# A change to a kernel

A Trainium2 kernel in raw Bass. Each change is traced through the code before it is run; then its result is given, and at the end why.

## The kernel

This version passes the check below. Parts that the changes do not touch are left out, as marked.

~~~python
from contextlib import ExitStack
import numpy as np
import concourse.bass as bass
from concourse import mybir
F32 = mybir.dt.float32
I32 = mybir.dt.int32
BF16 = mybir.dt.bfloat16
ALU = mybir.AluOpType
ACT = mybir.ActivationFunctionType
AX = mybir.AxisListType
P = 128
DEPTH = 4
TPG = 4
# ... lines 14 to 16 left out
        self.eng, self.sem, self.n, self.i, self.per = eng, sem, 0, None, 0
    def value(self):
        return self.n if self.i is None else self.i * self.per + (self.n - self.start * self.per)
    def link(self, ins):
        ins.then_inc(self.sem, 1)
        self.n += 1
        self.eng.wait_ge(self.sem, self.value())
    def enter(self, i, per, start=0):
        self.i, self.per, self.at, self.start = i, per, self.n, start
# ... lines 26 to 28 left out
def build(nc, a, out):
    N, D = a["x"].shape
    E = a["src"].shape[0]
    NT = -(-N // P)
    LAST = N - (NT - 1) * P
    EP = next(p for p in range(P, 0, -1) if E % p == 0)
    EC = E // EP
    H, _, O = a["L0_gnn_Ws"].shape
    R = a["L1_gnn_rel_emb"].shape[0]
    NE, _, FH = a["L0_ffn_w1"].shape
    FF = a["L1_ffn_w1"].shape[1]
    KD = D // P
    MT = (2 * N + NE * (P - 1)) // P
# ... lines 42 to 47 left out
    CH = 5
    NCH = NT // CH
# ... lines 50 to 59 left out
    def sb(name, shape, dt=F32, c=ctx):
        return c.enter_context(nc.sbuf_tensor(name, shape, dt))
# ... lines 62 to 64 left out
    def sem(name):
        phase_sems.append(nc.alloc_semaphore(name=name))
        return phase_sems[-1]
# ... lines 68 to 71 left out
    X = sb("X", [P, NT, D])
# ... lines 73 to 75 left out
    slot_row = sb("slot_row", [P, 2, MT], I32)
    unit_tile = [sb(f"unit_tile{l}", [P, 512 // TPUS[l]], I32) for l in range(2)]
    ident = sb("ident", [P, P])
    ident_b = sb("ident_b", [P, P], BF16)
    own = [sb(f"own{l}", [P, NT, h, 3], BF16) for l, h in enumerate((H, 1))]
    own_f = [sb(f"own_f{l}", [P, 2, NT, h]) for l, h in enumerate((H, 1))]
    iota = sb("iota", [P, R])
    ones = sb("ones", [P, P])
# ... lines 84 to 89 stand in the diff
    def hold(eng, name):
        eng.sem_inc(turn[name], 1)
    def ring(G, depth):
        def pipeline(eng, ahead, behind, step, beside=None, turns=0, beside2=None, turns2=0):
            for s in range(-ahead, depth):
                step(s, None)
            if beside:
                with eng.Fori(1, 1 + turns) as q:
# ... lines 98 to 110 left out
        def locate(s, dyn, shift):
            if dyn is None:
                g = s + shift
                return None if g < 0 or g >= G else (g, g // depth, g % depth)
            q, r = dyn
            return q * depth + (r + shift), q + (r + shift) // depth, (r + shift) % depth
        def back(eng, s, g, n, per=1, extra=0):
            if not isinstance(g, int) or g - n >= 0:
                eng.wait_ge(s, (g - n + 1) * per + extra)
        return pipeline, locate, back
    by_tiles = ring(NT, CH)
    def bank(eng, s, at):
        t, q, r = at
        by_tiles[2](eng, s, t, next(n for n in range(1, CH + 1) if (r - n) % CH % 2 == r % 2))
    def split_own(link, l):
        v = nc.vector
        value, rest = own_f[l][:, 0, :, :], own_f[l][:, 1, :, :]
        link(v.tensor_copy(own[l][:, :, :, 0], value))
# ... lines 129 to 134 stand in the diff
            ins = nc.vector.bn_stats(sixes[:, at, :].rearrange("p a s -> p (a s)"),
                                     X[:, at, :].rearrange("p a d -> p (a d)"))
        return ins
    class Dense:
        def __init__(self, tag, c, width):
            self.width, self.leaving = width, None
            self.pipeline, self.locate, self.back = by_tiles
            self.xn = sb(tag + "_xn", [P, CH, D], c=c)
            self.xT = sb(tag + "_xT", [P, CH, KD, P], c=c)
            self.psT = ps(tag + "_psT", [P, 2, 512], c)
            self.psF = ps(tag + "_psF", [P, 2, 512], c)
# ... lines 146 to 155 stand in the diff
            link(v.tensor_tensor(gap, even_mean, odd_mean, ALU.subtract))
# ... lines 157 to 165 stand in the diff
            var = norm_of[:, 2, bass.ds(t0, n)]
            nc.scalar.activation(var, var, ACT.Sqrt, bias=eps[:, :], scale=1.0 / D).then_inc(self.std, 1)
        def normalised(self, dst, t):
            return nc.vector.tensor_scalar(dst, X[:, bass.ds(t, 1), :].rearrange("p a d -> p (a d)"),
                                           norm_of[:, 0, bass.ds(t, 1)], norm_of[:, 3, bass.ds(t, 1)],
                                           ALU.subtract, ALU.mult)
        def norm(self, dve, at):
            t, q, r = at
            self.back(dve, self.turned, t, CH)
# ... lines 175 to 180 stand in the diff
            bank(pe, self.copied, at)
            for j in range(KD):
                ins = pe.transpose(self.psT[:, r % 2, j * P:(j + 1) * P], self.xn[:, r, j * P:(j + 1) * P],
                                   ident[:, :])
            ins.then_inc(self.turned, 1)
        def copy(self, act, at):
            t, q, r = at
            act.wait_ge(self.turned, t + 1)
            self.back(act, self.product, t, CH)
# ... lines 190 to 220 left out
    class Sort:
        def __init__(self, tag, c, rows, cols, buckets, unit, units, oh=None, run=None, psum=None):
# ... lines 223 to 236 left out
        def vector(self, dve, link, bucket, tile_of_unit, where, parts, placed):
# ... lines 238 to 269 left out
            for u in range(0, self.units, n):
                m = min(n, self.units - u)
                part = view[:, 0:B * m].rearrange("p (u b) -> p u b", b=B)
# ... lines 273 to 276 left out
    CB = 25
    NBLK = EC // CB
    NB = NT + 1
    CK = 8
    PIECE = 4096
    COLS = 4 * CK
    ROWS = -(-(EP * CB + NT * 2 * (CK - 1)) // COLS)
    SROWS = ROWS + -ROWS % 16
    KC = COLS // CK
    TILES = 4 * P
# ... lines 287 to 289 left out
    GROUPS = [-(-n * u // TPG) for n, u in zip(UNITS, TPUS)]
    ST = [g * TPG for g in GROUPS]
    UNITS_L = [s // u for s, u in zip(ST, TPUS)]
    FIELDS = (2, 2)
    KINDS = (1, 2)
    assert max(ST) <= TILES
    NUM = 10 * NBLK * NB + NBLK * KC * NB
# ... lines 297 to 300 left out
    unumber = sb("unumber", [P, 4])
    COPIES = (2, 1)
    rec_d = [[dram(f"records{l}_{i}", (CHUNKS + NBLK * SROWS * KC, CK * FIELDS[l]), F32) for i in range(COPIES[l])]
             for l in range(2)]
    seg = [sb(f"seg{l}", [P, ST[l]]) for l in range(2)]
    other = [sb(f"other{l}", [P, ST[l]], I32) for l in range(2)]
# ... lines 307 to 312 left out
    def span(flat, at, n, *shape):
        names = " ".join("abcd"[:len(shape)])
        return flat[0:shape[0] if n is None else n, at:at + int(np.prod(shape))]\
            .rearrange(f"p ({names}) -> p {names}", **dict(zip("abcd", shape)))
    class EdgeSort:
        def __init__(self, l, hot, run, field, tot):
            self.l, self.tpu, self.nf = l, TPUS[l], FIELDS[l]
            self.hot, self.run = (m[0:EP, :].rearrange("p (k b c) -> p k b c", k=NBLK, b=NB) for m in (hot, run))
            self.flat_hot, self.flat_run = hot, run
            self.field, self.tot, self.planes = field, tot, None
        def keep_places(self, c):
            tag = f"s{self.l}_"
            self.base = sb(tag + "base", [EP, NBLK, NB], c=c)
            self.pos = sb(tag + "pos", [EP, 3, EC], I32, c=c)
            self.chunk = sb(tag + "chunk", [P, NBLK, KC], I32, c=c)
            self.small = sb(tag + "small", [P, 6, NB], c=c)
            self.smalli = sb(tag + "smalli", [P, 2, NB], I32, c=c)
            self.chunkf = sb(tag + "chunkf", [P, NBLK, KC], c=c)
            self.unitf = sb(tag + "unitf", [P, 4], c=c)
        def count_signals(self):
# ... lines 333 to 338 left out
        def keep_moves(self):
            tag = f"s{self.l}_"
            self.marked, self.put, self.kept, self.landed, self.merged, self.turned = (
                sem(tag + n) for n in ("marked", "put", "kept", "landed", "merged", "turned"))
            self.scattered = [sem(tag + f"scattered{i}") for i in range(COPIES[self.l])]
            self.rowed, self.row_stored = sem(tag + "rowed"), sem(tag + "row_stored")
        def buckets(self, link, keyi, keyb, key):
            v = nc.vector
            link(v.tensor_scalar(keyi[:, :], key, P.bit_length() - 1, None, ALU.arith_shift_right))
            link(v.tensor_copy(keyb[:, :], keyi[:, :]))
# ... lines 349 to 354 left out
        def pack(self, link, keyi, key, other):
            v = nc.vector
            link(v.tensor_scalar(keyi[:, :], key, P - 1, None, ALU.bitwise_and))
            link(v.tensor_scalar(self.field[:, :, 0], keyi[:, :], 1.0, float(PIECE), ALU.add, ALU.mult))
            link(v.tensor_tensor(self.field[:, :, 0], self.field[:, :, 0], other, ALU.add))
        def runs(self, link):
            v = nc.vector
            n = NB * CB
# ... lines 363 to 368 left out
        def totals_of_runs(self):
            v = nc.vector
            end = self.run[:, :, :, CB - 1]
            v.tensor_copy(self.tot[:, :, 0:1], end[:, :, 0:1])
            return v.tensor_tensor(self.tot[:, :, 1:], end[:, :, 1:], end[:, :, 0:NB - 1], ALU.subtract)
        def count(self, pe, total, earlier):
            flat = self.tot[:, :, :].rearrange("p k b -> p (k b)")
            pe.matmul(total[:, 0:NBLK * NB], ones_b[0:EP, :], flat, start=True, stop=True)
            pe.matmul(earlier[0:EP, 0:NBLK * NB], before_b[0:EP, 0:EP], flat, start=True, stop=True)\
                .then_inc(self.counted, 1)
        def views(self, work):
            nn = NBLK * NB
            flat = [work[:, j * nn:(j + 1) * nn] for j in range(8)]
            numi = [work[:, j * nn:(j + 1) * nn].bitcast(I32) for j in (8, 9)]
            within = work[:, 10 * nn:NUM].rearrange("p (k j b) -> p k j b", k=NBLK, j=KC)
            def by_block(m):
                return m.rearrange("p (k b) -> p k b", k=NBLK)
            def by_bucket(m):
                return m.rearrange("p (b k) -> p b k", k=NBLK)
            return flat, numi, within, by_block, by_bucket
        def starts(self, link, work, total, earlier):
            v = nc.vector
            nn = NBLK * NB
            flat, numi, within, by_block, by_bucket = self.views(work)
            size, run, start = (by_block(flat[j]) for j in range(3))
            ahead = by_bucket(flat[7])
            link(v.tensor_copy(by_bucket(flat[4]), by_block(total[:, 0:nn]).rearrange("p k b -> p b k")))
            link(v.tensor_tensor_scan(flat[5], flat[4], flat[4], 0.0, ALU.add, ALU.max))
            link(v.tensor_tensor(flat[6], flat[5], flat[4], ALU.subtract))
            link(v.tensor_tensor(ahead, by_bucket(flat[6]),
                                 by_bucket(flat[6])[:, :, 0:1].to_broadcast([P, NB, NBLK]), ALU.subtract))
            link(v.scalar_tensor_tensor(numi[0], flat[7], float(CK - 1), flat[4], ALU.add, ALU.add))
            link(v.tensor_scalar(numi[1], numi[0], CK.bit_length() - 1, None, ALU.arith_shift_right))
            link(v.tensor_copy(flat[5], numi[1]))
            link(v.tensor_copy(numi[0], flat[7]))
# ... lines 404 to 418 left out
        def units(self, link, work):
            v = nc.vector
            flat, numi, within, by_block, by_bucket = self.views(work)
            s, si = self.small, self.smalli
            per = self.tpu * P // CK
            link(v.tensor_scalar(si[:, 0, :], by_bucket(flat[5])[:, :, NBLK - 1], float(per - 1), None, ALU.add))
            link(v.tensor_scalar(si[:, 1, :], si[:, 0, :], per.bit_length() - 1, None, ALU.arith_shift_right))
            link(v.tensor_copy(s[:, 2, :], si[:, 1, :]))
            link(v.tensor_tensor_scan(s[:, 3, :], s[:, 2, :], s[:, 2, :], 0.0, ALU.add, ALU.max))
            link(v.tensor_tensor(s[:, 4, :], s[:, 3, :], s[:, 2, :], ALU.subtract))
            link(v.tensor_scalar(s[:, 5, :], s[:, 4, :], float(per), None, ALU.mult))
        def chunks(self, link, work):
            v, s = nc.vector, self.small
            flat, numi, within, by_block, by_bucket = self.views(work)
            start = by_block(flat[2])
            moved = by_bucket(flat[6])
            link(v.tensor_tensor(moved, moved, s[:, 5, :].unsqueeze(2).to_broadcast([P, NB, NBLK]), ALU.add))
            delta, step = by_block(flat[7]), by_block(flat[5])
            link(v.tensor_tensor(delta, moved.rearrange("p b k -> p k b"), start, ALU.subtract))
            link(v.tensor_copy(delta[:, :, NT], dump[:, :]))
            link(v.tensor_copy(flat[5], flat[7]))
            link(v.tensor_tensor(step[:, :, 1:], delta[:, :, 1:], delta[:, :, 0:NT], ALU.subtract))
            full = [P, NBLK, KC, NB]
            link(v.tensor_tensor(within, quad[:, :].unsqueeze(1).unsqueeze(3).to_broadcast(full),
                                 start.unsqueeze(2).to_broadcast(full), ALU.is_ge))
            link(v.tensor_tensor(within, within, step.unsqueeze(2).to_broadcast(full), ALU.mult))
            link(v.tensor_reduce(self.chunkf[:, :, :], within, AX.X, ALU.add))
            v.tensor_tensor(self.chunk[:, :, :], self.chunkf[:, :, :],
                            quad[:, :].unsqueeze(1).to_broadcast([P, NBLK, KC]), ALU.add).then_inc(self.addressed, 1)
        def unit_starts(self, link, work):
            v, s = nc.vector, self.small
            within = self.views(work)[2]
            nu = 4 // self.tpu
            few = [P, nu, NT]
            link(v.tensor_tensor(within[:, 0, 0:nu, 0:NT], unumber[:, 0:nu].unsqueeze(2).to_broadcast(few),
                                 s[:, 4, 0:NT].unsqueeze(1).to_broadcast(few), ALU.is_ge))
            link(v.tensor_reduce(self.unitf[:, 0:nu], within[:, 0, 0:nu, 0:NT], AX.X, ALU.add))
            v.tensor_scalar(self.unitf[:, 0:nu], self.unitf[:, 0:nu], -1.0, None, ALU.add).then_inc(self.unit_ready, 1)
        def select(self, link, k, n, chosen, hot=None):
            v = nc.vector
            at, blocks = slice(k * CB, (k + n) * CB), slice(k, k + n)
            full = [EP, n, NB, CB]
            picked = chosen[:, 0:n, :, :]
            link(v.tensor_tensor(picked, self.run[:, blocks, :, :], self.base[:, blocks, :].unsqueeze(3).to_broadcast(full),
                                 ALU.add))
            if hot is None:
                link(v.tensor_tensor(picked, picked, self.hot[:, blocks, :, :], ALU.mult))
            else:
                runs = self.flat_run[0:EP, k * NB * CB:(k + 1) * NB * CB]
                steps = hot.rearrange("p b c -> p (b c)")
                v.tensor_copy(steps[:, 0:1], runs[:, 0:1])
                link(v.tensor_tensor(steps[:, 1:], runs[:, 1:], runs[:, 0:NB * CB - 1], ALU.subtract))
                link(v.tensor_tensor(picked, picked, hot.unsqueeze(1), ALU.mult))
            link(v.tensor_reduce(self.pos[:, 0, at].rearrange("p (k c) -> p k c", c=CB),
                                 picked.rearrange("p k b c -> p k c b"), AX.X, ALU.max))
            v.tensor_scalar(self.pos[:, 1, at], self.pos[:, 0, at], COLS.bit_length() - 1, None,
# ... lines 475 to 485 left out
        def mark(self, dve, link, k, rows, cols, moved):
# ... lines 487 to 489 left out
            if k >= bufs:
                dve.wait_ge(self.put, k - bufs + 1)
# ... lines 492 to 501 left out
            v.tensor_tensor(moved[:, k % bufs, :, :, :], cols[:, :, :].unsqueeze(2).to_broadcast(full),
                            source[:, at, :].unsqueeze(3).to_broadcast(full), ALU.mult).then_inc(self.marked, 1)
        def place(self, pe, k, rows, moved, psum):
# ... lines 505 to 512 left out
            ins.then_inc(self.put, 1)
        def keep(self, act, k, psum, ordered):
            act.wait_ge(self.put, k + 1)
# ... lines 516 to 518 left out
        def keep_planes(self, dve, k, psum, ordered):
            v = nc.vector
            dve.wait_ge(self.put, k + 1)
            plane = psum[0:ROWS, 0:4 * COLS].rearrange("p (f c) -> p c f", f=4)
            v.tensor_reduce(ordered[0:ROWS, k, :, 0], plane[:, :, 0:3], AX.X, ALU.add)
            v.tensor_copy(ordered[0:ROWS, k, :, 1], plane[:, :, 3]).then_inc(self.kept, 1)
        def scatter(self, pool, k, ordered):
            pool.wait_ge(self.kept, k + 1)
            n = COPIES[self.l]
            if k >= n:
                pool.wait_ge(self.scattered[k % n], 16 * KC * (k // n))
# ... lines 530 to 534 left out
        def load(self, sp, copies):
            n = COPIES[self.l]
            for i, lines in enumerate(copies):
                sp.wait_ge(self.scattered[i], 16 * KC * -(-(NBLK - i) // n))
                sp.dma_start(lines, rec_d[self.l][i][0:CHUNKS, :].rearrange("(g p c) w -> p g (c w)", p=P, c=P // CK))\
                    .then_inc(self.landed, 16)
        def merge(self, dve, copies):
            dve.wait_ge(self.landed, 16 * len(copies))
            nc.vector.tensor_tensor(copies[0], copies[0], copies[1], ALU.add).then_inc(self.merged, 1)
# ... lines 544 to 548 left out
        def turn(self, pe, lines, banks):
            self.whole(pe)
            pe.wait_ge(self.kept, NBLK)
            for f in range(self.nf):
# ... lines 553 to 555 left out
                ins.then_inc(self.turned, 1)
        def unpack(self, dve, link, banks, key, other, rest):
            v = nc.vector
            n = key.shape[1]
            dve.wait_ge(self.turned, 1)
# ... lines 561 to 564 left out
            for f, plane in enumerate(rest):
                dve.wait_ge(self.turned, f + 2)
                link(v.tensor_copy(plane, banks[f + 1][:, 0:n]))
        def number_rows(self, dve, link, lines, rowi, rowb):
            v = nc.vector
            self.whole(dve)
            field = lines[:, :, :].rearrange("p g (e f) -> p g e f", f=self.nf)
            link(v.tensor_copy(rowi, field[:, :, :, 0]))
            link(v.tensor_scalar(rowi, rowi, PIECE.bit_length() - 1, None, ALU.arith_shift_right))
            ins = v.tensor_scalar(rowb[:, :, 0, :], rowi, -1.0, None, ALU.add)
            if KINDS[self.l] > 1:
                ins = v.tensor_copy(rowb[:, :, 1, :], field[:, :, :, 1])
            ins.then_inc(self.rowed, 1)
        def store_rows(self, sp, rowb):
            sp.wait_ge(self.rowed, 1)
            sp.dma_start(seg_d[self.l].rearrange("(g p) w -> p g w", p=P),
                         rowb[:, :, :, :].rearrange("p g k e -> p g (k e)")).then_inc(self.row_stored, 16)
            sp.wait_ge(self.row_stored, 16)
        def turn_units(self, pe, psum):
            pe.wait_ge(self.unit_ready, 1)
            for j in range(4 // self.tpu):
                ins = pe.matmul(psum[:, j * P:(j + 1) * P], self.unitf[:, j:j + 1].to_broadcast([P, P]), ident[:, :],
                                start=True, stop=True)
            ins.then_inc(self.unit_turned, 1)
        def keep_units(self, dve, psum):
            dve.wait_ge(self.unit_turned, 1)
            n = 512 // self.tpu
            nc.vector.tensor_copy(unit_tile[self.l][:, :], psum[:, 0:n]).then_inc(self.unit_kept, 1)
    segi = sb("segi", [P, max(ST)], I32)
    c1 = ctx.enter_context(ExitStack())
    hot_run = sb("hot_run", [P, 2, NBLK * NB * CB], BF16, c=c1)
    flat_hot, flat_run = hot_run[:, 0, :], hot_run[:, 1, :]
    es1 = EdgeSort(1, flat_hot, flat_run, sb("field1", [EP, EC, FIELDS[1]], c=c1),
                   sb("tot1", [EP, NBLK, NB], BF16, c=c1))
    keyb1 = sb("keyb1", [EP, EC], BF16, c=c1)
    with ExitStack() as c:
        raw = sb("raw", [EP, 3, EC], I32, c=c)
        elem = sb("elem", [EP, EC], c=c)
        psS = ps("sort_ps", [P, 3, 512], c)
        es = EdgeSort(0, flat_hot, flat_run, sb("field0", [EP, EC, FIELDS[0]], c=c),
                      sb("tot0", [EP, NBLK, NB], BF16, c=c))
        es.keep_places(c)
        es.count_signals()
        es.start_signals()
        es.keep_moves()
# ... lines 610 to 615 stand in the diff
        chosen = sb("chosen", [EP, 2, NB, CB], c=c)
        ordered = sb("ordered0", [P, NBLK, COLS, FIELDS[0]], c=c)
        lines = sb("lines0", [P, TILES // P, P * FIELDS[0]], c=c)
        lines_b = span(work, 0, P, TILES // P, P * FIELDS[0])
# ... lines 620 to 629 stand in the diff
        awb = sb("awb", [P, H, 2 * O + 1], c=c)
        biasrow = sb("biasrow", [P, W0], c=c)
        awprod = sb("awprod", [P, H, O], c=c)
        frow = sb("frow", [P, CH, A0], c=c)
        wloaded, wready, fready, fstored = sem("wloaded"), sem("wready"), sem("fready"), [sem(f"fst{r}") for r in range(CH)]
        with nc.Block() as block:
# ... lines 636 to 642 stand in the diff
                for j in range(KD):
                    sp.dma_start(wcat[:, j, 0:D].rearrange("p (h o) -> p h o", h=H),
                                 a["L0_gnn_Ws"][:, j * P:(j + 1) * P, :].rearrange("h p o -> p h o"))\
                        .then_inc(wloaded, 16)
                sp.dma_start(awb[:, :, :].rearrange("p h o -> p (h o)"),
                             a["L0_gnn_aw"].rearrange("h o -> (h o)").partition_broadcast(P)).then_inc(wloaded, 16)
                sp.dma_start(biasrow[:, 0:D],
                             a["L0_gnn_bs"].rearrange("h o -> (h o)").partition_broadcast(P)).then_inc(wloaded, 16)
                sp.dma_start(X[:, 0:NT - 1, :], a["x"][0:(NT - 1) * P, :].rearrange("(t p) d -> p t d", p=P))\
                    .then_inc(xloaded, 16)
                sp.wait_ge(zeroed, 1)
                sp.dma_start(X[0:LAST, NT - 1, :], a["x"][(NT - 1) * P:N, :]).then_inc(xloaded, 16)
                sp.wait_ge(blank_set, 2)
                for l in range(2):
                    for m in rec_d[l]:
                        sp.dma_start(m[0:CHUNKS, :].rearrange("(p t) w -> p (t w)", p=P),
                                     blank[:, 0:CHUNKS // P * CK * FIELDS[l]]).then_inc(blanked, 16)
                def store(s, dyn):
                    t, q, r = dn.locate(s, dyn, 0)
# ... lines 662 to 669 stand in the diff
            @block.gpsimd
            def _(pool):
                g = nc.gpsimd
                g.memset(ones_b[:, :], 1.0).then_inc(consts, 1)
                g.memset(ident[:, :], 0.0).then_inc(consts, 1)
                g.memset(before[:, :], 1.0).then_inc(consts, 1)
                g.memset(ones[:, :], 1.0).then_inc(consts, 1)
                g.memset(eps[:, :], 1e-5).then_inc(consts, 1)
                g.memset(padrow[:, :], 0.0).then_inc(consts, 1)
                g.iota(iota[:, :], [[1, R]], base=0, channel_multiplier=0,
                       allow_small_or_imprecise_dtypes=True).then_inc(consts, 1)
                g.iota(quad[:, :], [[1, KC]], base=0, channel_multiplier=KC,
                       allow_small_or_imprecise_dtypes=True).then_inc(consts, 1)
                g.iota(dump[:, :], [[SROWS * KC, NBLK]], base=CHUNKS, channel_multiplier=0,
                       allow_small_or_imprecise_dtypes=True).then_inc(consts, 1)
                g.iota(unumber[:, :], [[P, 4]], base=0, channel_multiplier=1,
                       allow_small_or_imprecise_dtypes=True).then_inc(consts, 1)
                pool.wait_ge(consts, 10)
                g.affine_select(out=ident[:, :], in_=ident[:, :], compare_op=ALU.not_equal, fill=1.0, base=0,
                                pattern=[[-1, P]], channel_multiplier=1).then_inc(consts, 1)
                g.affine_select(out=before[:, :], in_=before[:, :], compare_op=ALU.is_gt, fill=0.0, base=0,
                                pattern=[[1, P]], channel_multiplier=-1).then_inc(consts, 1)
                g.affine_select(out=padrow[:, NT - 1:NT], in_=padrow[:, NT - 1:NT], compare_op=ALU.is_gt, fill=1.0,
                                base=LAST, pattern=[[0, 1]], channel_multiplier=-1).then_inc(consts, 1)
                pool.wait_ge(consts, 13)
                g.tensor_copy(before_b[:, :], before[:, :]).then_inc(consts, 1)
                g.tensor_copy(ident_b[:, :], ident[:, :]).then_inc(consts, 1)
                g.tensor_copy(iota_b[:, :], iota[:, :]).then_inc(consts, 1)
                g.memset(blank[:, :], 0.0).then_inc(blank_set, 1)
                g.memset(ordered[:, :, :, :], 0.0).then_inc(blank_set, 1)
                pool.wait_ge(blanked, 48)
# ... lines 701 to 706 stand in the diff
                link = ch.link
# ... lines 708 to 728 stand in the diff
                                             aw, ALU.mult))
# ... lines 730 to 741 stand in the diff
                def features(at):
                    t, q, r = at
                    if not isinstance(t, int) or t >= CH:
                        dve.wait_ge(fstored[r], q * 16)
                    v.tensor_tensor(frow[:, r, :], dn.psF[:, r % 2, 0:A0], biasrow[:, 0:A0], ALU.add)\
# ... lines 747 to 763 stand in the diff
                dn.run_act(act)
            @block.tensor
            def _(pe):
# ... lines 767 to 776 stand in the diff
    def edge_phase(l, c, table, width, accw, acc, heads, post):
        tag = f"e{l}_"
        tpu = TPUS[l]
        units = TPG // tpu
        rows = sb(tag + "rows", [P, DEPTH, TPG, width + (R // 2 if l else 0)], c=c)
        gidx = sb(tag + "gidx", [P, DEPTH, TPG], I32, c=c)
        kinds = KINDS[l]
        oh = sb(tag + "oh", [P, DEPTH, TPG, P], BF16 if l else F32, c=c)
# ... lines 785 to 792 left out
        S = {n: sem(tag + n) for n in names}
# ... lines 794 to 802 left out
        pipeline, locate, back = ring(GROUPS[l], DEPTH)
        with nc.Block() as block:
# ... lines 805 to 838 left out
            def _(dve):
# ... lines 840 to 880 left out
                def add(at, tiles, j):
# ... lines 882 to 884 left out
                    if not (isinstance(g, int) and g == 0 and j == 0):
                        dve.wait_ge(S["added"], g * units + j)
                    d = acc[:, bass.ds(tiles[j], 1), :].rearrange("p a w -> p (a w)")
                    v.tensor_tensor(d, d, psO[:, units * (r % (4 // units)) + j, 0:accw], ALU.add).then_inc(S["added"], 1)
# ... lines 889 to 975 left out
    with ExitStack() as c2:
        acc0 = sb("acc0", [P, NT, A0], c=c2)
        with ExitStack() as c:
# ... lines 979 to 996 left out
            def l0_own(dve, v, at, rows, psA, sc, S, fetched):
                g, q, r = at
                dve.wait_ge(S["own_e"], g + 1)
                v.tensor_reduce(sc[:, r % 2, :, :], psA[:, r % 2, 0:TPG * H * 3]
                                .rearrange("p (t h j) -> p t h j", t=TPG, h=H), AX.X, ALU.add).then_inc(S["own_used"], 1)
            def l0_edge(dve, v, at, rows, psA, sc, S, fetched):
# ... lines 1003 to 1005 left out
                v.tensor_tensor(s, s, edge_term[:, bass.ds(g * TPG, TPG), :], ALU.add).then_inc(own_summed, 1)
            def l0_pair(dve, v, at, rows, psA, sc, S, fetched):
# ... lines 1008 to 1011 left out
                v.tensor_tensor(s, s, rows[:, r, :, D:D + H], ALU.add).then_inc(s_score, 1)
# ... lines 1013 to 1036 left out
            def l1_hot(q, r):
                if r % 2 == 0:
                    b = (q - 1) * 2 + r // 2
                    hold(nc.vector, "dve")
                    nc.vector.tensor_scalar(es1.hot[:, :, bass.ds(b, 1), :].rearrange("p k a c -> p k (a c)"),
                                            keyb1[:, :].rearrange("p (k c) -> p k c", c=CB),
                                            iota[0:EP, bass.ds(b, 1)], None, ALU.is_equal).then_inc(bucket_marked, 1)
            def l1_runs(q, r):
                n = NB * CB
                if r % 2 == 0:
                    k = (q - (1 + HOT_TURNS)) * 2 + r // 2
                    nc.vector.wait_ge(bucket_marked, NB)
# ... lines 1049 to 1064 left out
        with ExitStack() as c:
            XN = sb("XN", [P, NT, D], c=c)
            dn = Dense("ln1", c, NE)
            dn.leaving = [sem(f"ln1_stored{r}") for r in range(CH)]
# ... lines 1069 to 1101 left out
            with nc.Block() as block:
                @block.sync
                def _(sp):
# ... lines 1105 to 1113 left out
                    def store(s, dyn):
                        t, q, r = dn.locate(s, dyn, 0)
                        sp.wait_ge(dn.normed, t + 1)
                        sp.dma_start(token_d[bass.ds((t + 1) * P, P), :], dn.xn[:, r, :]).then_inc(dn.leaving[r], 16)
                    dn.pipeline(sp, 0, 0, store)
                    sp.wait_ge(zfilled, 48)
                    for r in range(CH):
                        sp.wait_ge(dn.leaving[r], 16 * NCH)
# ... lines 1122 to 1219 left out
                def _(act):
                    act.wait_ge(es1.counted, 1)
                    nc.scalar.activation(counts[:, 0, :], psE[:, 0, 0:NBLK * NB], ACT.Copy)
                    nc.scalar.activation(counts[0:EP, 1, :], psE[0:EP, 1, 0:NBLK * NB], ACT.Copy).then_inc(counts_kept, 1)
# ... lines 1224 to 1247 left out
            with ExitStack() as cc:
# ... lines 1249 to 1294 left out
                pipeline, locate, back = ring(MT, WD)
                with nc.Block() as block:
# ... lines 1297 to 1312 left out
                    def _(pool):
                        for s in range(1 - DEPTH, MT + 2):
                            t = s + DEPTH - 1
                            if t < MT:
                                if t >= DEPTH:
                                    pool.wait_ge(S["turned"], t - DEPTH + 1)
# ... lines 1319 to 1377 left out
                    def _(act):
# ... lines 1379 to 1381 left out
                        for s in range(-1, MT + 1):
                            if s + 1 < MT:
                                t = s + 1
                                act.wait_ge(S["turned"], t + 1)
# ... lines 1386 to 1403 left out
                    def _(pe):
                        for s in range(-1, MT + 1):
                            if s + 1 < MT:
# ... lines 1407 to 1413 left out
                                ins.then_inc(S["turned"], 1)
# ... lines 1415 to 1443 left out
    with ExitStack() as c4:
# ... lines 1445 to 1447 left out
        with ExitStack() as c:
            wl = sb("wl", [P, KD, 2 * D], c=c)
            with ExitStack() as cc:
# ... lines 1451 to 1453 left out
                parts = frow[:, :, :].bitcast(BF16)
# ... lines 1455 to 1462 left out
                wloaded, wready, chain = sem("w4_loaded"), sem("w4_ready"), sem("chain4")
# ... lines 1464 to 1466 left out
                with nc.Block() as block:
                    @block.sync
                    def _(sp):
                        sp.dma_start(wn[:, :, 0:D], a["L1_gnn_weight_neighbor"].rearrange("(j p) n -> p j n", p=P))\
                            .then_inc(wloaded, 16)
# ... lines 1472 to 1480 left out
                        def store(s, dyn):
                            t, q, r = dn.locate(s, dyn, 0)
                            sp.wait_ge(fready, t + 1)
                            sp.dma_start(table1[bass.ds(t * P, P), :], frow[:, r, :]).then_inc(fstored[r], 16)
# ... lines 1485 to 1489 left out
                    def _(pool):
                        for i in range(NCH):
                            pool.wait_ge(token_land[i], 32)
                            pool.sem_inc(token_have, 1)
                    @block.vector
                    def _(dve):
# ... lines 1496 to 1498 left out
                        dve.wait_ge(wloaded, 16)
# ... lines 1500 to 1502 left out
                        dve.sem_inc(wready, 1)
# ... lines 1504 to 1514 left out
                        dve.sem_inc(rel_kept, 1)
# ... lines 1516 to 1525 left out
                        def moments(i):
                            mix(i)
                            hold(dve, "dve")
                            halves(i * CH, CH).then_inc(moment_steps, 1)
                            steps = [1]
                            dve.wait_ge(moment_steps, i * (dn.LINKS) + 1)
                            def link(ins):
                                steps[0] += 1
                                ins.then_inc(moment_steps, 1)
                                dve.wait_ge(moment_steps, i * dn.LINKS + steps[0])
                            dn.moments(dve, link, i, i * CH, CH)
                            assert steps[0] == dn.LINKS
# ... lines 1538 to 1595 left out
                    def _(pe):
                        pe.wait_ge(wloaded, 16)
# ... lines 1598 to 1602 left out
                        pe.wait_ge(wready, 1)
# ... lines 1604 to 1618 left out
            inverse = sb("inverse", [P, 2, TPG], c=c)
            pipeline, locate, back = ring(GROUPS[1], DEPTH)
# ... lines 1621 to 1624 left out
            def l1_counts(act, at, rows, S):
# ... lines 1626 to 1629 left out
                for t in range(TPG):
                    ins = nc.scalar.activation(away[:, t, :], iota_b[:, :], ACT.Abs, scale=-1.0,
                                               bias=etype1[:, bass.ds(g * TPG + t, 1)])
# ... lines 1633 to 1637 left out
            def l1_own(dve, v, at, rows, psA, sc, S, fetched):
                g, q, r = at
                dve.wait_ge(S["own_e"], g + 1)
                v.tensor_reduce(mine[:, r % 2, :], psA[:, r % 2, 0:TPG * 3].rearrange("p (t j) -> p t j", t=TPG),
                                AX.X, ALU.add).then_inc(S["own_used"], 1)
            def l1_pair(dve, v, at, rows, psA, sc, S, fetched):
# ... lines 1644 to 1647 left out
                v.tensor_tensor(s, rows[:, r, :, 0:1], mine[:, r % 2, :].unsqueeze(2), ALU.add).then_inc(own_summed, 1)
# ... lines 1649 to 1662 left out
            def l1_inverse(dve, v, at, rows, psA, sc, oh, S):
# ... lines 1664 to 1667 left out
                v.reciprocal(inverse[:, r % 2, :], sc[:, r % 2, :, 0]).then_inc(tail, 1)
# ... lines 1669 to 1701 left out
            def l1_sync(sp, S):
                sp.wait_ge(S["acc_zero"], 2)
                sp.sem_inc(loop_kept, 1)
# ... lines 1705 to 1713 left out
        with ExitStack() as c:
# ... lines 1715 to 1723 left out
            pipeline, locate, back = by_tiles
# ... lines 1725 to 1792 left out
    with ExitStack() as c:
# ... lines 1794 to 1812 left out
        xland, wloaded, chain, rowland, kept_rows = (sem(n) for n in ("w6_xl", "w6_loaded", "chain6", "rowland", "kept_rows6"))
# ... lines 1814 to 1820 left out
        with nc.Block() as block:
            @block.sync
            def _(sp):
                with nc.allow_non_contiguous_dma(reason="one small vector, row j * 128 + p to partition p"):
                    sp.dma_start(wrc[:, :, :], a["L1_ffn_wr"].rearrange("(j p) o -> p j o", p=P)).then_inc(wloaded, 16)
                sp.dma_start(brc[:, :], a["L1_ffn_br"].partition_broadcast(P)).then_inc(wloaded, 16)
# ... lines 1827 to 1836 left out
                with sp.Fori(0, NCH - 1) as i:
                    sp.wait_ge(final, i + 1)
                    sp.dma_start(out[bass.ds(i * (CH * P), CH * P), :].rearrange("(t p) d -> p t d", p=P),
                                 X[:, bass.ds(i * CH, CH), :]).then_inc(outd, 16)
                sp.wait_ge(final, NCH)
                t0 = (NCH - 1) * CH
                sp.dma_start(out[t0 * P:(NT - 1) * P, :].rearrange("(t p) d -> p t d", p=P), X[:, t0:NT - 1, :])\
                    .then_inc(outd, 16)
                sp.dma_start(out[(NT - 1) * P:N, :], X[0:LAST, NT - 1, :]).then_inc(outd, 16)
                sp.wait_ge(outd, 16 * (NCH + 1))
            @block.vector
            def _(dve):
# ... lines 1849 to 1851 left out
                dve.wait_ge(wloaded, 32)
                dn.moments(dve, link, 0, 0, NT)
                def scores(at):
# ... lines 1855 to 1857 left out
                    dn.normalised(Z[:, bass.ds(t, 1), :].rearrange("p a d -> p (a d)"), t).then_inc(kept_rows, 1)
# ... lines 1859 to 1887 left out
            def _(act):
                dn.scalar_std(act, 0, 0, NT)
                def keep(t):
# ... lines 1891 to 1895 left out
                def chunk(i, beside=lambda n: None):
                    for n in range(NH):
# ... lines 1898 to 1902 left out
                        nc.scalar.activation(hid[:, m, h * HALF:(h + 1) * HALF], psHid[:, h, 0:HALF],
                                             ACT.Gelu_apprx_tanh, bias=b1[:, m:m + 1]).then_inc(gelu, 1)
# ... lines 1905 to 1917 left out
            def _(pe):
                pe.wait_ge(wloaded, 32)
# ... lines 1920 to 1923 left out
                def chunk(i, beside=lambda n: None):
# ... lines 1925 to 1937 left out
                    pe.sem_inc(chunk_free, 1)
# ... lines 1939 to 1947 left out
                    pe.sem_inc(hfree, 1)
# ... lines 1949 to 1953 left out
                pe.sem_inc(hfree, 1)
# ... lines 1955 to 1959 left out
            def _(pool):
                pool.sem_inc(chunk_free, 1)
                pool.wait_ge(kept_rows, NT)
                nc.gpsimd.tensor_tensor(X[:, :, :], X[:, :, :], Z[:, :, :], ALU.add).then_inc(residual, 1)
# ... lines 1964 to 1990 left out
~~~

## The check

Each version is built for the chip and then run in the instruction-level simulator with its race detector on. The run must end, and the outputs must be finite and agree with the reference within bounds. A version can fail by a data race, a semaphore race, a deadlock, NaN or inf, wrong values, a read of memory that it has not written, or a refusal by the build. The simulator fills memory that was never written with NaN and refuses most reads of bytes that still belong to an earlier tile. The race detector takes semaphore waits and drains, with what follows from them, as order. Queue order serves between TensorE's matmuls and transposes, except in the row-tile case below; on another engine it does not order a compute instruction's write after an earlier compute instruction's read, whatever the distance. It also counts as data races, when nothing orders them, two engines on one PSUM bank and 32-partition quadrant, reads included; two matmuls from different row tiles of one tiling mode into one bank and quadrant; and two Pool instructions in which different Q7 cores both read or both write the same 16 partitions, the cores being counted from each operand's start partition. A wait on an engine's compute instruction covers its earlier compute instructions. Most reads of SBUF or PSUM bytes last written under another tensor's name are refused, padding included.

## Change 1, to the kernel above

~~~diff
--- before.py
+++ after.py
@@ -84,6 +84,7 @@
     before = sb("before", [P, P])
     padrow = sb("padrow", [P, NT])
     eps = sb("eps", [P, 1])
+    cell = sb("table_cell", [P, 1])
     sixes = sb("sixes", [P, NT, 6])
     norm_of = sb("norm_of", [P, 4, NT])
     turn = {e: ctx.enter_context(nc.semaphore(f"turn_{e}")) for e in ("pool", "dve", "act", "sp", "pe")}
@@ -129,6 +130,8 @@
         link(v.tensor_tensor(rest, value, own[l][:, :, :, 0], ALU.subtract))
         link(v.tensor_copy(own[l][:, :, :, 1], rest))
         link(v.tensor_tensor(own[l][:, :, :, 2], rest, own[l][:, :, :, 1], ALU.subtract))
+    def ready_table(act, func):
+        nc.scalar.activation(cell[:, :], eps[:, :], func)
     def halves(t0, n):
         for t in range(n):
             at = bass.ds(t0 + t, 1)
@@ -146,10 +149,10 @@
             self.spread, self.std, self.normed, self.turned, self.copied, self.product, self.used = (
                 sem(tag + "_" + n) for n in ("spread", "std", "normed", "turned", "copied", "product", "used"))
         LINKS = 7
-        def moments(self, dve, link, i, t0, n):
+        def variance(self, link, t0, n):
             v = nc.vector
             at = bass.ds(t0, n)
-            mean, gap, var, inv = (norm_of[:, j, at] for j in range(4))
+            mean, gap, var = (norm_of[:, j, at] for j in range(3))
             even_mean, even_var, odd_mean, odd_var = (sixes[:, at, j] for j in (1, 2, 4, 5))
             link(v.tensor_tensor(mean, even_mean, odd_mean, ALU.add))
             link(v.tensor_scalar(mean, mean, 0.5, None, ALU.mult))
@@ -157,9 +160,18 @@
             link(v.tensor_tensor(gap, gap, gap, ALU.mult))
             link(v.tensor_tensor(var, even_var, odd_var, ALU.add))
             v.scalar_tensor_tensor(var, gap, D / 4.0, var, ALU.mult, ALU.add).then_inc(self.spread, 1)
+        def inverse(self, dve, link, i, t0, n):
+            at = bass.ds(t0, n)
             dve.wait_ge(self.std, i + 1)
             hold(dve, "dve")
-            link(v.reciprocal(inv, var))
+            link(nc.vector.reciprocal(norm_of[:, 3, at], norm_of[:, 2, at]))
+        def moments(self, dve, link, i, t0, n):
+            self.variance(link, t0, n)
+            self.inverse(dve, link, i, t0, n)
+        def shift(self, t0, n):
+            at = bass.ds(t0, n)
+            return nc.vector.scalar_tensor_tensor(norm_of[:, 1, at], norm_of[:, 0, at], -1.0, norm_of[:, 3, at],
+                                                  ALU.mult, ALU.mult)
         def scalar_std(self, act, i, t0, n):
             act.wait_ge(self.spread, i + 1)
             hold(act, "act")
@@ -175,6 +187,14 @@
             if self.leaving and (not isinstance(t, int) or t >= CH):
                 dve.wait_ge(self.leaving[r], q * 16)
             self.normalised(self.xn[:, r, :], t).then_inc(self.normed, 1)
+        def scaled(self, act, at):
+            t, q, r = at
+            self.back(act, self.turned, t, CH)
+            if self.leaving and (not isinstance(t, int) or t >= CH):
+                act.wait_ge(self.leaving[r], q * 16)
+            nc.scalar.activation(self.xn[:, r, :], X[:, bass.ds(t, 1), :].rearrange("p a d -> p (a d)"), ACT.Identity,
+                                 bias=norm_of[:, 1, bass.ds(t, 1)], scale=norm_of[:, 3, bass.ds(t, 1)])\
+                .then_inc(self.normed, 1)
         def transposes(self, pe, at):
             t, q, r = at
             pe.wait_ge(self.normed, t + 1)
@@ -610,6 +630,8 @@
         keyi = sb("keyi", [EP, EC], I32, c=c)
         keyb = sb("keyb", [EP, EC], BF16, c=c)
         work = sb("work", [P, 2 * CB * (ROWS + FIELDS[0] * COLS)], c=c)
+        es.kept_numbers = sb("kept_numbers", [P, 4 * NBLK * NB], c=c)
+        es.buffer_at = CB * ROWS
         rows = work[0:EP, 0:2 * CB * ROWS].rearrange("p (k c r) -> p k c r", k=2, c=CB)
         moved = work[0:EP, 2 * CB * ROWS:].rearrange("p (k c f j) -> p k c f j", k=2, c=CB, f=FIELDS[0])
         cols = sb("cols", [EP, CB, COLS], c=c)
@@ -620,10 +642,10 @@
         rowi = sb("row_numbers0", [P, TILES // P, P], I32, c=c)
         rowb = sb("row_out0", [P, TILES // P, KINDS[0], P], BF16, c=c)
         blank = sb("blank", [P, CHUNKS // P * CK * FIELDS[1]], c=c)
-        assert NUM <= 2 * CB * (ROWS + FIELDS[0] * COLS)
         blank_set, blanked = sem("blank_set"), sem("blanked")
         banks = [psS[:, f, :] for f in range(FIELDS[0])]
         loaded, xloaded, consts, zeroed = sem("edges_loaded"), sem("x_loaded"), sem("consts"), sem("x_zeroed")
+        sources = sem("sources_loaded")
         chain = sem("chain1")
         dn = Dense("ln0", c, W0)
         wcat = sb("wcat", [P, KD, W0], c=c)
@@ -636,7 +658,7 @@
             @block.sync
             def _(sp):
                 flat = "(p c) -> p c"
-                sp.dma_start(raw[:, 0, :], a["src"].rearrange(flat, p=EP)).then_inc(loaded, 16)
+                sp.dma_start(raw[:, 0, :], a["src"].rearrange(flat, p=EP)).then_inc(sources, 16)
                 sp.dma_start(raw[:, 1, :], a["dst"].rearrange(flat, p=EP)).then_inc(loaded, 16)
                 sp.dma_start(elem[:, :], a["edge_weight"].rearrange(flat, p=EP)).then_inc(loaded, 16)
                 sp.dma_start(raw[:, 2, :], a["edge_type_200"].rearrange(flat, p=EP)).then_inc(loaded, 16)
@@ -662,8 +684,6 @@
                     sp.wait_ge(fready, t + 1)
                     sp.dma_start(table0[bass.ds(t * P, P), :], frow[:, r, :]).then_inc(fstored[r], 16)
                 dn.pipeline(sp, 0, 0, store)
-                sp.wait_ge(es.put, NBLK)
-                es.load(sp, (lines[:, :, :], lines_b))
                 es.store_rows(sp, rowb)
                 for r in range(CH):
                     sp.wait_ge(fstored[r], 16 * NCH)
@@ -701,6 +721,8 @@
                 pool.wait_ge(es.addressed, 1)
                 for k in range(NBLK):
                     es.scatter(pool, k, ordered)
+                pool.wait_ge(es.put, NBLK)
+                es.load(pool, (lines[:, :, :], lines_b))
             @block.vector
             def _(dve):
                 ch = Chain(dve, chain)
@@ -708,21 +730,17 @@
                 v = nc.vector
                 v.memset(X[:, NT - 1, :], 0.0).then_inc(zeroed, 1)
                 dve.wait_ge(consts, 16)
-                dve.wait_ge(loaded, 64)
+                dve.wait_ge(sources, 16)
                 es.buckets(link, keyi, keyb, raw[:, 0, :])
                 es.mark_buckets(link, keyb)
+                dve.wait_ge(loaded, 48)
                 es.pack(link, keyi, raw[:, 0, :], raw[:, 1, :])
                 link(v.tensor_copy(es.field[:, :, 1], elem[:, :]))
                 es.runs(link).then_inc(es.totals, 1)
                 dve.wait_ge(es.counted, 1)
                 es.starts(link, work, psS[:, 0, :], psS[:, 1, :])
-                es.units(link, work)
-                es.chunks(link, work)
-                es.unit_starts(link, work)
                 es.select(link, 0, 1, chosen)
-                es.keep_units(dve, psS[:, 0, :])
-                dve.wait_ge(wloaded, 16 * (KD + 2))
-                for part, off in ((1, 0), (0, H)):
+                def attention(part, off):
                     aw = awb[:, :, part * O:(part + 1) * O]
                     for j in range(KD):
                         link(v.tensor_tensor(awprod[:, :, :], wcat[:, j, 0:D].rearrange("p (h o) -> p h o", h=H),
@@ -730,12 +748,26 @@
                         link(v.tensor_reduce(wcat[:, j, D + off:D + off + H], awprod[:, :, :], AX.X, ALU.add))
                     link(v.tensor_tensor(awprod[:, :, :], biasrow[:, 0:D].rearrange("p (h o) -> p h o", h=H),
                                          aw, ALU.mult))
-                    link(v.tensor_reduce(biasrow[:, D + off:D + off + H], awprod[:, :, :], AX.X, ALU.add))
-                dve.sem_inc(wready, 1)
+                    return v.tensor_reduce(biasrow[:, D + off:D + off + H], awprod[:, :, :], AX.X, ALU.add)
                 for k in range(NBLK):
                     es.mark(dve, link, k, rows, cols, moved)
+                    if k == 0:
+                        es.units(link, work)
+                        es.chunks(link, work)
                     if k % 2 == 0 and k + 1 < NBLK:
                         es.select(link, k + 1, 2, chosen)
+                    if k == 3:
+                        es.unit_starts(link, work)
+                    if k == 5:
+                        es.keep_units(dve, psS[:, 0, :])
+                        dve.wait_ge(wloaded, 16 * (KD + 2))
+                    if k in (7, 9):
+                        attention(*((1, 0) if k == 7 else (0, H))).then_inc(wready, 1)
+                    if k == 11:
+                        es1.buckets(link, keyi, keyb1, raw[:, 1, :])
+                    if k == 13:
+                        es1.pack(link, keyi, raw[:, 1, :], raw[:, 0, :])
+                        link(v.tensor_copy(es1.field[:, :, 1], raw[:, 2, :]))
                 dve.wait_ge(xloaded, 32)
                 link(halves(0, NT))
                 dn.moments(dve, link, 0, 0, NT)
@@ -747,17 +779,18 @@
                         .then_inc(fready, 1)
                     v.tensor_tensor(own_f[0][:, 0, bass.ds(t, 1), :].rearrange("p a h -> p (a h)"),
                                     dn.psF[:, r % 2, A0:W0], biasrow[:, A0:W0], ALU.add).then_inc(dn.used, 1)
+                    if isinstance(t, int) and t == NT - 4:
+                        es.merge(dve, (lines[:, :, :], lines_b))
+                    if isinstance(t, int) and t == NT - 2:
+                        es.number_rows(dve, link, lines, rowi[:, :, :], rowb)
                 dn.run_dve(dve, features)
                 dve.wait_ge(dn.used, NT)
                 split_own(link, 0)
-                es1.buckets(link, keyi, keyb1, raw[:, 1, :])
-                es1.pack(link, keyi, raw[:, 1, :], raw[:, 0, :])
-                link(v.tensor_copy(es1.field[:, :, 1], raw[:, 2, :]))
-                es.merge(dve, (lines[:, :, :], lines_b))
-                es.number_rows(dve, link, lines, rowi[:, :, :], rowb)
                 es.unpack(dve, link, banks, seg[0][:, :], other[0][:, :], (weight0[:, :],))
             @block.scalar
             def _(act):
+                act.wait_ge(consts, 16)
+                ready_table(act, ACT.Sqrt)
                 act.wait_ge(blank_set, 2)
                 for k in range(NBLK):
                     es.keep(act, k, psS[:, 2, :], ordered)
@@ -767,10 +800,11 @@
                 pe.wait_ge(consts, 16)
                 pe.wait_ge(es.totals, 1)
                 es.count(pe, psS[:, 0, :], psS[:, 1, :])
-                es.turn_units(pe, psS[:, 0, :])
                 for k in range(NBLK):
                     es.place(pe, k, rows, moved, psS[:, 2, :])
-                pe.wait_ge(wready, 1)
+                    if k == 3:
+                        es.turn_units(pe, psS[:, 0, :])
+                pe.wait_ge(wready, 2)
                 dn.run_pe(pe, wcat)
                 es.turn(pe, lines, banks)
     end_phase()
~~~

### Trace

1. Hunks in order.
 - Adds `cell` [P,1] fp32.
 - Adds `ready_table`: ScalarE reads `eps`, writes `cell`.
 - Splits `moments` into `variance` and `inverse`; adds `shift`, which writes `norm_of` row 1.
 - Adds `scaled`: ScalarE writes `xn` and increments `normed`.
 - Adds `es.kept_numbers` [P, 4*NBLK*NB] and `es.buffer_at = CB * ROWS`.
 - Drops the assert on NUM against the width of `work`; adds semaphore `sources`.
 - `src` load: counted on `sources` instead of `loaded`.
 - SP loses the wait on `put` and `es.load`; Pool gains both after its scatters.
 - DVE: waits are split; `units`, `chunks`, `unit_starts`, `keep_units`, attention and the es1 work move inside the mark loop; merge and numbering move into `features`.
 - ScalarE: waits for 16 consts, then `ready_table`.
 - PE: `turn_units` after `place(3)`; `wready` 2.

2. `cell`, `ready_table`. `eps` is set by `g.memset(eps[:, :], 1e-5).then_inc(consts, 1)`, and `act.wait_ge(consts, 16)` covers it: the printed increments are ten, three and three, 16 in all. Both operands are SBUF, legal for ScalarE. `cell` has one writer and no printed reader. This closes.

3. The `moments` split. `variance` followed by `inverse` issues the same seven DVE instructions: five linked, one incrementing `spread`, then the reciprocal behind `dve.wait_ge(self.std, i + 1)`. `LINKS = 7` is unaffected, since the linked count is unchanged. `shift` and `scaled` have no printed caller in this diff; `run_act` is left out and unaltered. This closes.

4. `sources` and `loaded`. `raw[:, 0, :]` posts 16 on `sources`; `dst`, weight and type post 3 * 16 = 48 on `loaded`. `buckets` reads only `raw[:, 0, :]` behind `sources` 16. `pack` reads `raw[:, 1, :]` and `elem` behind `dve.wait_ge(loaded, 48)`, which is the full count of the three, so all have landed. The es1 reads of `raw[:, 2, :]` at k = 13 come later still. This closes.

5. `es.kept_numbers` and `buffer_at`: who uses them? `views` is printed whole and no hunk changes it: `flat = [work[:, j * nn:(j + 1) * nn] for j in range(8)]`, `numi` at 8 and 9, `within = work[:, 10 * nn:NUM]`. Neither name occurs there or in any other printed line. So the eight flat arrays and `within` still lie in `work` from column 0, with nn = NBLK*NB and NUM = 14*nn when KC = COLS/CK = 32/8 = 4.

6. What else lies in `work`? `rows = work[0:EP, 0:2 * CB * ROWS]` with two slots of 25*ROWS columns, then `moved` with two slots of 25*2*32 = 1600 columns. Slot 0 of `rows` is columns 0 to 25*ROWS. Together the four slots tile the entire width 50*(ROWS + 64), in partitions 0 to EP.
 Earlier the DVE finished `units`, `chunks` and `unit_starts` before `mark(0)`, so the scratch was dead when `rows` was written. Now it is not.

7. Trip k = 0. `es.starts` fills the flats, `select(0, 1)` runs, then `mark(0)` writes `rows` slot 0 and `moved[:, 0]`, the last with `.then_inc(self.marked, 1)`. Then `units` reads `flat[5]` and `chunks` reads `flat[2]`, `flat[6]`.
 Where is `flat[2]`? Columns 2nn to 3nn. The old assert held, so 14nn <= 50*(ROWS + 64), hence 3nn <= 10.72*(ROWS + 64). That is at most 25*ROWS whenever ROWS >= 49. With EP near 128, ROWS is at least 3200/32 = 100, so `flat[2]` is inside slot 0 and `mark(0)` has overwritten `start`. EP itself is not printed as a number.
 Consequence: `start` holds mark's row data instead of run starts. `delta` and the comparison against `quad` are then wrong. The steps telescope towards `delta[:, :, NT]`, which is `dump`, so chunks tend to land in the dump region. These are wrong addresses, and not necessarily out of bounds.

8. Does `chunks` also race with PE? After `mark(0)`, `place(0)` may run: PE is released by `marked`. `chunks` writes `within`, columns 10nn to 14nn, and `flat[5]` to `flat[7]`, with no DVE wait on `put` in between; `mark` waits on `put` only `if k >= bufs`. Where `within` covers part of `moved` slot 0, columns 50*ROWS to 50*ROWS + 1600, the DVE write and PE's read of slot 0 are unordered. An example: nn = 576, ROWS = 116 gives `within` 5760 to 8064 and `moved` slot 0 at 5800 to 7400, an overlap. The sizes are not printed, so this one depends on them.

9. Trip k = 3, `es.unit_starts`. It writes `within[:, 0, 0:nu, 0:NT]`, starting at column 10nn, over all P partitions. Every column of `work` belongs to a slot 0 or a slot 1 of `rows` or `moved`. `mark(3)` has waited `put` >= 3 - bufs + 1 = 2 with two buffers, so only `place(0)` and `place(1)` are known done. `place(2)` reads slot 0 and `place(3)` reads slot 1; either may be in flight.
 No wait between `mark(3)` and `unit_starts` names `put`: k = 3 is odd, so `select` is skipped, and links wait on the DVE chain only. So wherever 10nn falls, the DVE write meets an unordered PE read, unless `place`, partly left out, skips those columns. The engines are independent processors ordered only by semaphores, as the Trainium skill's architecture page states.

10. Other hunks. `es.load` on Pool waits `put` NBLK and all scatters, so `lines_b` over `work` follows the last PE read; SWDGE may issue these copies, as no cast is visible. `merge` waits `landed` 32, two copies of 16. SP's `store_rows` waits `rowed`, and `number_rows` runs within the final features provided the last trips pass integers; the body of `pipeline` is left out.

11. PE and DVE at `turn_units`: `unit_ready` comes after `mark(3)`, PE reaches it after `place(3)`, and `keep_units` at k = 5 waits `unit_turned`. PE needs no mark beyond 3 for this, so there is no cycle. Bank 0 of `psS` was last read by `starts`, before `unit_ready`. `attention` increments `wready` twice, PE waits 2. These close.

12. Weighing. The scratch still sits in `work`, because `views` was not changed to use `kept_numbers` and `buffer_at`. Two faults follow: unordered DVE writes against PE's reads of the marked buffers (steps 8, 9), and a destroyed `start` giving wrong chunk addresses (step 7). The race is met in the mark loop, well before any output is compared; wrong values would show only at the end. The forecast is a data race on `work`.

Verdict before the run: it fails with a data race (chance of passing: 4 in 100).

### Result

The version failed with a data race.

~~~text
RaceCondition: Single-core race (core 0)
WRITE(work) without proper synchronization with prior op READ(work) which is PE instruction #3, but this WRITE is only synchronized with PE instructions through #2.
Prior Instruction I-1174 :  PE Matmult wait:S[s0_marked]>=1 out=[dt.float32@sort_ps_set+1024:[[1536, 109], [1, 64]]] in=[dt.float32@work_set+5450:[[8650, 125], [1, 64]], dt.float32@work_set:[[8650, 125], [1, 109]]] start_tensor_calc=True stop_tensor_calc=False tile_size=(128, 128) tile_position=(0, 0) 
Current Instruction I-560 : DVE TensorTensor wait:S[chain1]>=42 out=[dt.float32@work_set+4420:[[8650, 128], [1, 1768]]] in=[dt.float32@quad_set:[[4, 128], [0, 17], [1, 4], [0, 26]], dt.float32@work_set+884:[[8650, 128], [26, 17], [0, 4], [1, 26]]] op=AluOpType.is_ge  update:S[chain1]++1
~~~

## Trying a fix

Step 8, resting on step 5. The DVE's `within` covers `work` columns 4420 to 6188; the PE read starts at 5450, `moved` slot 0. `views` must use `kept_numbers` for live flats and `buffer_at` for `within`; steps 7 and 9 need the same, `unit_starts` outside `work`.

~~~diff
--- before.py
+++ after.py
@@ -341,4 +341,5 @@
             self.flat_hot, self.flat_run = hot, run
             self.field, self.tot, self.planes = field, tot, None
+            self.kept_numbers, self.buffer_at = None, 0
         def keep_places(self, c):
             tag = f"s{self.l}_"
@@ -399,7 +400,18 @@
         def views(self, work):
             nn = NBLK * NB
-            flat = [work[:, j * nn:(j + 1) * nn] for j in range(8)]
-            numi = [work[:, j * nn:(j + 1) * nn].bitcast(I32) for j in (8, 9)]
-            within = work[:, 10 * nn:NUM].rearrange("p (k j b) -> p k j b", k=NBLK, j=KC)
+            if self.kept_numbers is None:
+                areas = [work[:, j * nn:(j + 1) * nn] for j in range(10)]
+                within = work[:, 10 * nn:NUM]
+            else:
+                end = self.buffer_at + KC * nn
+                areas = [None] * 10
+                for i, j in enumerate((2, 5, 6, 7)):
+                    areas[j] = self.kept_numbers[:, i * nn:(i + 1) * nn]
+                for i, j in enumerate((0, 1, 3, 4, 8, 9)):
+                    areas[j] = work[:, end + i * nn:end + (i + 1) * nn]
+                within = work[:, self.buffer_at:end]
+            flat = areas[0:8]
+            numi = [m.bitcast(I32) for m in areas[8:10]]
+            within = within.rearrange("p (k j b) -> p k j b", k=NBLK, j=KC)
             def by_block(m):
                 return m.rearrange("p (k b) -> p k b", k=NBLK)
@@ -468,10 +480,13 @@
         def unit_starts(self, link, work):
             v, s = nc.vector, self.small
-            within = self.views(work)[2]
             nu = 4 // self.tpu
             few = [P, nu, NT]
-            link(v.tensor_tensor(within[:, 0, 0:nu, 0:NT], unumber[:, 0:nu].unsqueeze(2).to_broadcast(few),
+            if self.kept_numbers is None:
+                reached = self.views(work)[2][:, 0, 0:nu, 0:NT]
+            else:
+                reached = self.kept_numbers[:, 0:nu * NT].rearrange("p (j b) -> p j b", b=NT)
+            link(v.tensor_tensor(reached, unumber[:, 0:nu].unsqueeze(2).to_broadcast(few),
                                  s[:, 4, 0:NT].unsqueeze(1).to_broadcast(few), ALU.is_ge))
-            link(v.tensor_reduce(self.unitf[:, 0:nu], within[:, 0, 0:nu, 0:NT], AX.X, ALU.add))
+            link(v.tensor_reduce(self.unitf[:, 0:nu], reached, AX.X, ALU.add))
             v.tensor_scalar(self.unitf[:, 0:nu], self.unitf[:, 0:nu], -1.0, None, ALU.add).then_inc(self.unit_ready, 1)
         def select(self, link, k, n, chosen, hot=None):
@@ -633,4 +648,6 @@
         es.kept_numbers = sb("kept_numbers", [P, 4 * NBLK * NB], c=c)
         es.buffer_at = CB * ROWS
+        assert NBLK * KC * NB <= CB * ROWS
+        assert es.buffer_at + NUM - 4 * NBLK * NB <= 2 * CB * (ROWS + FIELDS[0] * COLS)
         rows = work[0:EP, 0:2 * CB * ROWS].rearrange("p (k c r) -> p k c r", k=2, c=CB)
         moved = work[0:EP, 2 * CB * ROWS:].rearrange("p (k c f j) -> p k c f j", k=2, c=CB, f=FIELDS[0])
~~~

After `mark(0)` only `within` uses `work`, at 2725 to 4493 inside `rows` slot 1, which `mark(1)` fills later. Flats 2, 5, 6 and 7 survive outside it, and `unit_starts` reuses them when dead. The remaining scratch ends at 7145 of 8650 columns. `es1` keeps its old layout. The risks are left-out lines of `starts` and a hidden fault in the moved merge or numbering; a pass is likely. Chance of passing: 77 in 100.

The patched version passed the check.

The run confirms the patched layout in the simulator; it was not run on a chip. The patch cures the fault: the scratch used after `mark(0)` no longer meets slot 0 of `rows` or `moved`, and `chunks` still runs after `mark(0)`. The other six arrays, at 4493 to 7145, lie over part of slot 1 of `rows`, slot 0 of `moved` and the start of slot 1 of `moved`; no printed line uses them after `mark(0)`. It adds no wait and gives up no overlap. The asserts hold: 1768 <= 2725 and 7145 <= 8650. No run tested the moved merge and numbering alone. Left-out lines of `starts` could have relied on the old layout.

## Why change 1 failed

Engines run in parallel and are ordered only by semaphores, as the Trainium skill's architecture page states; a DVE write over columns that PE still reads needs a wait on that read. Before the change all scratch work preceded `mark(0)`, which releases PE. A chip would likely be harmed (not run): `mark(0)` also overwrites `start`, at 884 to 1326, before `chunks` reads it, and that error needs no unlucky timing.

The trace in hindsight. The forecast was right, and step 8 decided it. Its sample sizes were guesses; the message gives `nn` 442 and `ROWS` 109, which settles that doubt. Two details are wrong without effect on the forecast. In step 4 `elem` is read by the `tensor_copy` after `pack`, not by `pack`. Step 10's reason is backwards: by the Trainium skill's DMA page a cast needs SWDGE, so Pool may issue these copies with or without one. Step 7's second fault follows from the columns, and it is wider than the step says: `flat[5]`, at 2210 to 2652, which `units` reads, and the first 73 columns of `flat[6]` also lie in `rows` slot 0. Its landing in the dump region is a guess, not run. The patched version keeps all three apart. Step 9's `unit_starts` race, at column 4420 in `rows` slot 1, rests on a left-out `bufs`; the patched version moves that write to the start of `kept_numbers`, over the dead `flat[2]`.

To carry over. When work is moved past the point where a buffer sharing its scratch is filled and handed to another engine, lay out both column ranges and check for a wait on the reader before each moved write that falls in columns it reads, and for live values that the fill destroys.
